# A change to a kernel

A Trainium2 kernel in raw Bass. Each change is traced through the code before it is run; then its result is given, and at the end why.

## The inputs

From the reference program:

~~~python
kernel_name = 'mk_prb_d2_jaxref_r8_8b8ce5'
~~~

The reference program's inputs, by name, type and shape:

~~~text
L0_attn_x: float32 [8, 512, 128]
L0_attn_w_qkv: float32 [384, 128]
L0_attn_b_qkv: float32 [384]
L0_attn_w_out: float32 [128, 128]
L0_attn_b_out: float32 [128]
L0_ffn_Ws1: float32 [128, 64]
L0_ffn_Ws2: float32 [64, 128]
L0_ffn_W1: float32 [8, 128, 64]
L0_ffn_W2: float32 [8, 64, 128]
L0_ffn_Wr: float32 [128, 8]
L1_attn_w_in: float32 [384, 128]
L1_attn_w_out: float32 [128, 128]
L1_attn_beta: float32 [16, 11]
L1_ffn_gamma_light: float32 [128]
L1_ffn_wq_light: float32 [128, 512]
L1_ffn_wkv_light: float32 [128, 1024]
L1_ffn_wo_light: float32 [512, 128]
L1_ffn_q_routing_token: float32 [128]
L1_ffn_kv_routing_token: float32 [128]
L1_ffn_gamma_heavy: float32 [128]
L1_ffn_wq_heavy: float32 [128, 512]
L1_ffn_wkv_heavy: float32 [1024, 128]
L1_ffn_wo_heavy: float32 [512, 128]
~~~

## The kernel

This version passes the check below. Parts that the changes do not touch are left out, as marked.

~~~python
import math
from contextlib import ExitStack
import concourse.bass as bass
from concourse import mybir
from concourse.alu_op_type import AluOpType as ALU
ACT = mybir.ActivationFunctionType
F32 = mybir.dt.float32
BF16 = mybir.dt.bfloat16
I32 = mybir.dt.int32
AX = mybir.AxisListType
P = 128
B, S, D = 8, 512, 128
T = S // P
# ... lines 14 to 22 left out
    def __init__(self, eng, sem, turn=0, per=0):
# ... lines 24 to 40 left out
class Mem:
# ... lines 42 to 45 left out
    def sem(self, name):
        sem = self.ctx.enter_context(self.nc.semaphore(self.phase + name))
        self.sems.append(sem.num)
# ... lines 49 to 54 left out
def setup(nc, g, w):
    with ExitStack() as ctx:
# ... lines 57 to 65 left out
        ps = g.ps
# ... lines 67 to 144 left out
        def _(dve):
# ... lines 146 to 160 left out
            for first in range(0, P, 32):
                quad = slice(first, first + 32)
                dve.tensor_copy(blk4[quad, :], g.blk[quad, quad]).then_inc(mb, 1)
            dve.wait_ge(mb, 4)
            for k in range(11):
                dve.tensor_scalar(g.mbeta[:, k, :], blk4[:], betac[:, k:k + 1], BETA_FACTOR[k], ALU.mult, ALU.mult).then_inc(mb, 1)
            dve.wait_ge(mb, 15)
            dve.wait_ge(moved, 7)
PRIME = 3
def upto(b, per, n):
# ... lines 171 to 182 stand in the diff
EXP_UNITS = ([[(h, 0, 0)] for h in range(4)] + [[(h, 1, 0), (h, 3, 3 * P)] for h in range(4)]
             + [[(h, 2, 0), (h + 1, 2, 2 * P)] for h in (0, 2)])
N_GRP = len(EXP_UNITS)
# ... lines 186 to 188 left out
QUAD_ENDS = (3, 7, 9)
QUADS = len(QUAD_ENDS)
N_PV = GROUPS * QUADS
def quad_of(u):
    grp, u = divmod(u, N_GRP)
    return grp * QUADS + next(q for q, end in enumerate(QUAD_ENDS) if u <= end)
# ... lines 195 to 201 stand in the diff
    if p1:
        put(L0_AT["v"], "v"), put(L0_AT["hidden"], "hidden"), put(L0_AT["logits"], "logits")
        first, end = L0_AT["max"]
        step = (end - first) / N_MAX
        for k in range(N_MAX):
            put(first + k * step, "max", k)
        for grp in range(GROUPS):
            last = first + ((grp + 1) * len(MAX_UNITS) - 1) * step
            put(last + L0_AT["parts"], "parts", grp)
            put(last + L0_AT["minus_max"], "minus_max", grp)
    if front:
        [put(u, "norm", n) for n, u in enumerate(L0_AT["norm"])]
        put(L0_AT["turn"], "turn")
        [put(u, "lay_out", n) for n, u in enumerate(L0_AT["lay_out"])]
        for n, u in enumerate(L0_AT["project"]):
            put(u, "project", n)
            for x, d in enumerate(L0_AT["split"]):
                put(u + d, "split", n, x)
    if p2:
        first, end = L0_AT["scores"]
        step = (end - first) / N_EXP
        for u in range(N_EXP):
            put(first + u * step, "scores", u)
            if u % N_GRP in QUAD_ENDS:
                put(first + (u + L0_AT["weigh"]) * step, "weigh", quad_of(u))
        for grp in range(GROUPS):
            put(first + (N_GRP * (grp + 1) + L0_AT["turn_out"]) * step, "turn_out", grp)
        put(L0_AT["out_turn"], "out_turn"), put(L0_AT["out_project"], "out_project")
    return [step for u in sorted(at) for step in at[u]]
def layer0(nc, g, w):
    with ExitStack() as ctx:
        m = Mem(nc, ctx, "l0_")
        ps = g.ps
# ... lines 235 to 258 left out
        (xn_made, turned, xnT_made, qk_proj, full_made, rest_made, second_made, split, stored, laid, laid_late,
         v_proj, v_made, h_proj, relu, squared, l_proj, l_made, scored, maxed, m_made, m_turned, mT_made, mlaid,
         st_made, exped, pv_done, OT_made, OT_turned, o_made, o_turned, oT_made, acc_made, x_made, x_bias, xnT_kept) = loop_sems = tuple(
# ... lines 262 to 278 left out
        def _(sp):
# ... lines 280 to 285 left out
            def turn(i, plan, a):
                for name, *idx in plan:
                    b = i + AHEAD[name]
                    n = idx[0] if idx else 0
                    if name == "minus_max":
                        sp.wait_ge(mT_made, upto(b, GROUPS, n + 1))
                        sp.dma_start(qS[1 - a][ROW_MAX:ROW_MAX + 3, 4 * n:4 * n + 4, :], mT[:]).then_inc(mlaid, 16)
                    elif name == "split" and idx[1] == 1:
                        sp.wait_ge(split, upto(b, 2, n + 1))
                        sp.wait_ge(laid, upto(b, 16 * LOADS, 0))
                        sp.wait_ge(laid_late, upto(b, 16 * LOADS, 0))
                        sp.dma_start(by_feature[n].rearrange("c p s -> p c s"), part[:, n, :, :]).then_inc(stored, 16)
                    elif name == "lay_out":
                        sp.wait_ge(stored, upto(b, 32, 32))
                        sp.sem_inc(held, 1)
                        sp.wait_ge(st_made, upto(b - 2, N_EXP, N_EXP // 2 * (n + 1)) if b >= 2 else 1)
                        half, landed = slice(n * H0 // 2, (n + 1) * H0 // 2), laid_late if n else laid
                        sp.dma_start(qS[a][ROW_MAX:ROW_MAX + 3, half, :], none[:].to_broadcast([3, H0 // 2, S])).then_inc(landed, 16)
                        for rows, side, parts in ((qS[a], 0, Q_PART), (kS[a], 1, K_PART)):
                            for r, c in enumerate(parts):
                                sp.dma_start(rows[HD0 * r:HD0 * r + HD0, half, :],
                                             by_feature[side, c].rearrange("(h d) s -> d h s", d=HD0)[:, half, :]).then_inc(landed, 16)
# ... lines 308 to 310 left out
        def _(pool):
# ... lines 312 to 321 left out
            def turn(i, plan, a):
                for name, *idx in plan:
                    b = i + AHEAD[name]
                    n = idx[0] if idx else 0
                    if name == "hidden":
                        pool.wait_ge(relu, upto(b, 1, 1))
                        pool.wait_ge(acc_made, upto(b - 1, 1, 0))
                        pool.tensor_tensor(h2[1 - a][:], hr[:], hr[:], ALU.mult).then_inc(squared, 1)
                    elif name == "norm" and n == 3:
                        pool.wait_ge(xn_made, upto(b, 1, 1))
                        x_b = g.xs[:, bass.ds(b * T, T), :]
                        pool.tensor_tensor(x_b, x_b, g.bo[:].rearrange("p (a d) -> p a d", a=1).to_broadcast([P, T, P]),
                                           ALU.add).then_inc(x_bias, 1)
                    elif name == "turn":
                        pool.wait_ge(xnT_made, upto(b, 1, 1))
                        pool.sem_inc(held, 1)
                        pool.tensor_copy(g.xnT_all[:, bass.ds(b * S, S)], xnT[:]).then_inc(xnT_kept, 1)
            pipelined(pool, turn, l0_plan)
        @block.tensor
        def _(pe):
            pe.wait_ge(v_set, 4)
            def turn(i, plan, a):
# ... lines 344 to 348 left out
                for name, *idx in plan:
                    b = i + AHEAD[name]
                    n = idx[0] if idx else 0
                    if name in EMPTIED:
                        for last, of, k in before:
                            sem, per = EMPTIED[last]
# ... lines 355 to 376 left out
                    elif name == "max":
# ... lines 378 to 391 left out
                        X = len(heads)
# ... lines 393 to 414 left out
                    elif name == "weigh":
# ... lines 416 to 422 left out
                        first = grp * N_GRP + (QUAD_ENDS[quad - 1] + 1 if quad else 0)
# ... lines 424 to 493 left out
        def _(dve):
            chains = {}
            def turn(i, plan, a):
                link = chains.setdefault(i < 0, Chain(dve, dch_pre if i < 0 else dch_post))
                for name, *idx in plan:
# ... lines 499 to 518 left out
                    elif name == "split" and idx[1] == 0:
                        dve.wait_ge(full_made, upto(b, 2, n + 1))
                        dve.wait_ge(split, upto(b, 2, n))
                        dve.tensor_tensor(rest[:], full[:], part[:, n, 0, :], ALU.subtract).then_inc(rest_made, 1)
                    elif name == "split":
                        dve.wait_ge(second_made, upto(b, 2, n + 1))
                        dve.tensor_tensor(part[:, n, 2, :], rest[:], part[:, n, 1, :], ALU.subtract).then_inc(split, 1)
                    elif name == "v":
                        dve.wait_ge(v_set, 4)
                        dve.wait_ge(v_proj, upto(b, 1, 1))
                        dve.wait_ge(pv_done, upto(b - 1, N_PV, 0))
# ... lines 530 to 538 left out
                    elif name == "max":
# ... lines 540 to 543 left out
                        dve.wait_ge(scored, upto(b, N_MAX, n + 1))
                        dve.tensor_reduce(mx[:, grp % 2, qt, heads[0]:heads[-1] + 1],
                                          ps[:, n % 2, 0:len(heads) * (qt + 1) * P].rearrange("p (h k) -> p h k", h=len(heads)),
                                          AX.X, ALU.max).then_inc(maxed, 1)
                    elif name == "parts":
# ... lines 549 to 553 left out
                        dve.tensor_tensor(mpart[:, :, 2, :], mrest[:], mpart[:, :, 1, :], ALU.subtract).then_inc(m_made, 1)
# ... lines 555 to 564 left out
                    elif name == "out_project":
# ... lines 566 to 568 left out
                        dve.tensor_tensor(x_b, ps[:, BANK_M, :].rearrange("p (t d) -> p t d", t=T), x_b,
                                          ALU.add).then_inc(x_made, 1)
            pipelined(dve, turn, l0_plan)
            dve.wait_ge(x_made, upto(B, 1, 0))
def gates(nc, g):
    N = B * T
    with ExitStack() as ctx:
# ... lines 576 to 579 left out
        topped, exped, dch, counted, summed, flagged = (m.sem(n) for n in "topped exped dch counted summed flagged".split())
        block = ctx.enter_context(nc.Block())
        @block.vector
        def _(dve):
# ... lines 584 to 587 left out
            dve.tensor_tensor(d[:, 0, :], top[:, :, 1], top[:, :, 0], ALU.subtract).then_inc(topped, 1)
            dve.wait_ge(exped, 1)
# ... lines 590 to 595 left out
            dve.tensor_reduce(total[:], g.gate[:], AX.XY, ALU.add).then_inc(counted, 1)
            dve.wait_ge(summed, 1)
# ... lines 598 to 600 left out
        def _(act):
            act.wait_ge(topped, 1)
            act.activation(d[:, 1, :], d[:, 0, :], ACT.Exp).then_inc(exped, 1)
# ... lines 604 to 610 left out
        def _(pe):
            pe.wait_ge(counted, 1)
            pe.matmul(g.ps[:, 0, 0:1], lhsT=g.ones[:], rhs=total[:], start=True, stop=True).then_inc(summed, 1)
def routed_experts(nc, g):
    with ExitStack() as ctx:
        m = Mem(nc, ctx, "ex_")
        ps = g.ps
# ... lines 618 to 622 left out
        (e_set, gate_copied, g_turned, gT_made, h_made, spread, relu_made, squared, gated, y_made, added) = (
            m.sem(n) for n in (
                "e_set gate_copied g_turned gT_made h_made spread relu_made squared gated y_made added").split())
# ... lines 626 to 638 left out
        def _(pe):
            with pe.If(pe.value_load(g.any_gate[0:1, 0:1]) > 0):
                pe.wait_ge(e_set, 2)
                with pe.Fori(0, B) as i:
# ... lines 643 to 647 left out
                    for c in range(4):
# ... lines 649 to 652 left out
                        pe.matmul(ps[:, 3 + c % 2, :], lhsT=esel[:, c, :, :], rhs=gT[:], start=True,
                                  stop=True).then_inc(spread, 1)
# ... lines 655 to 672 left out
        def _(dve):
            with dve.If(dve.value_load(g.any_gate[0:1, 0:1]) > 0):
                with dve.Fori(0, B) as i:
# ... lines 676 to 678 left out
                    for c in range(4):
                        dve.wait_ge(relu_made, i * 4 + c + 1)
                        dve.tensor_tensor(r2[:, c, :], r[:, c, :], r[:, c, :], ALU.mult).then_inc(squared, 1)
                        dve.wait_ge(spread, i * 4 + c + 1)
                        dve.wait_ge(squared, i * 4 + c + 2)
                        dve.tensor_tensor(r2[:, c, :], r2[:, c, :], ps[:, 3 + c % 2, :], ALU.mult).then_inc(gated, 1)
                    dve.wait_ge(y_made, i + 2)
                    x_b = g.xs[:, bass.ds(i * T, T), :]
                    dve.tensor_tensor(x_b, ps[:, 5, :].rearrange("p (t d) -> p t d", t=T), x_b, ALU.add).then_inc(added, 1)
# ... lines 688 to 690 left out
N_ITERS = 50
INNER = 7
OUTER = (N_ITERS - 1) // INNER
# ... lines 694 to 710 stand in the diff
    for k, step in enumerate(steps):
        for slot in slots[int(k * each):int((k + 1) * each)] if k < end else ():
            spread.extend(slot)
# ... lines 714 to 729 stand in the diff
    for w in range(T):
        for name, gap in GAPS.items():
            if windows and name == "project_out" and w < T - 1:
                steps.append(("scores", w + 1))
            if windows and (name, w) not in steps:
                steps.append((name, w))
            due += gap * each
            beside = [step for step in BESIDE.get((w, name), ()) if (norm if step[0] == "norm" else front)]
            while pieces and done < due - 1e-6:
                steps.append(pieces.pop(0))
                done += COST.get(steps[-1][0], 1)
# ... lines 741 to 751 stand in the diff
        m = Mem(nc, ctx, "l1_")
        ps = g.ps
        scale_all = m.sb("scale_all", [P, B, 3, T])
# ... lines 755 to 764 left out
        kvT = m.sb("kvT", [P, 11, 32])
        kvd = m.sb("kvd", [P, 11, 32])
# ... lines 767 to 788 left out
        var, rstd, norm, fine, tmp = (ob[:, 2, k * B * T:(k + 1) * B * T] for k in range(5))
# ... lines 790 to 797 left out
        (kblk_made, s_loaded, rmax_made, max_turned, row_made, max_spread, r_made, E_made, parted, summed, score_made, score_out, score_in,
         place_made, place_turned) = (m.sem(n) for n in (
             "kblk_made s_loaded rmax_made max_turned row_made max_spread r_made E_made parted summed score_made score_out score_in "
             "place_made place_turned").split())
# ... lines 802 to 812 stand in the diff
        all_xn, all_turned, all_xnT, s_proj, s_out, s_stored, scaled = (m.sem(n) for n in (
            "all_xn all_turned all_xnT s_proj s_out s_stored scaled").split())
        Y_COLS = slice(384, 512)
        PER = {"sum_keys": T, "cheb_out": 3, "cheb_project": 4, "local_q": 4, "local_k": 4, "local_v": 4}
        DONE = {"turn_xn": xn_turned, "turn_xr": xr_turned, "cheb_k": k_proj, "cheb_q": q_proj, "cheb_v": v_proj,
                "local_q": lq_proj, "local_k": lk_proj, "local_v": lv_proj, "sum_keys": kv_prod, "cheb_out": c_out,
# ... lines 819 to 828 stand in the diff
                continue
            if n == 0 or name.startswith("local"):
                opens.append((name, n))
                turning = (turning + 1) % 3
            bank_of[name, n] = 4 + turning
# ... lines 834 to 846 stand in the diff
                sp.sem_inc(sem, PRIME)
            for b in range(B):
                sp.wait_ge(s_out, b + 1)
                sp.dma_start(g.s_dram[:, b, :], s_rows[b]).then_inc(s_stored, 16)
            def turn(i, plan, a):
                for name, n in plan:
                    if name == "fetch":
                        sp.wait_ge(s_stored, 16 * B)
                        sp.dma_start(s[:], g.s_dram.rearrange("r b (e n) -> (r b e) n", e=8)).then_inc(s_loaded, 16)
                    elif name == "score":
                        sp.wait_ge(score_made, 1)
                        sp.dma_start(g.sc_dram.rearrange("r (e n) -> (r e) n", e=8), E[:]).then_inc(score_out, 16)
                        sp.wait_ge(score_out, 16)
                        sp.dma_start(sc[:], g.sc_dram).then_inc(score_in, 16)
# ... lines 861 to 869 left out
        def _(pe):
            for b in range(B + 1):
# ... lines 872 to 878 left out
                if b > 0:
                    pe.wait_ge(all_xnT, b)
                    if b > 4:
                        pe.wait_ge(s_out, b - 4)
# ... lines 883 to 892 stand in the diff
                        last[bank_of[name, n]] = (name, filling[name, n], i)
                for name, n in plan:
                    b = batch_of(i, name)
                    tok = slice(n * P, (n + 1) * P)
                    if name in DONE:
                        bank = bank_of[name, n]
                        mine = range(bank, bank + 4) if name == "cheb_out" else (bank,)
                        held = [last[k] for k in mine if k in last] if (name, n) in opens else []
                        for before in dict.fromkeys(piece for piece, _, _ in held):
# ... lines 902 to 929 left out
                    elif name == "sum_keys":
                        if n == 0:
# ... lines 932 to 934 left out
                            pe.wait_ge(tk_product, upto(b, 5, 5))
                        for first in range(0, P, 32):
                            heads = slice(first, first + 32)
                            ins = pe.matmul(ps[heads, bank, 0:11 * 32], lhsT=vc[:, n, heads], rhs=tk[:, :, n, heads],
                                            start=n == 0, stop=n == T - 1)
                    elif name == "cheb_out":
                        if n == 0:
                            pe.wait_ge(kvT_made, upto(b, 1, 1))
# ... lines 943 to 950 stand in the diff
                                heads = slice(32 * r, 32 * r + 32)
                                ins = pe.matmul(ps[32 * c:32 * c + 32, 4 + r, :], lhsT=kvd[heads, order, :], rhs=tq[heads, order, :],
                                                start=n == 0, stop=order + 4 > 10)
                    elif name == "cheb_project":
                        pe.wait_ge(ob_made, upto(b, 4, n + 1))
# ... lines 956 to 958 left out
                    if name in DONE:
                        ins.then_inc(DONE[name], 1)
                    if name == "scores":
# ... lines 962 to 969 left out
                        ins.then_inc(scored, 1)
                    elif name == "turned_scores":
                        pe.wait_ge(below_made, upto(b, T, n + 1))
# ... lines 973 to 975 left out
                        ins.then_inc(st_made, 1)
                    elif name == "weigh":
                        if n == 0:
                            pe.wait_ge(lv_made, upto(b, 4, 4))
                        pe.wait_ge(exped, upto(b, T, n + 1))
# ... lines 981 to 985 left out
                        ins.then_inc(pv_done, 1)
# ... lines 987 to 997 left out
                    elif name == "spread" and n == 0:
                        pe.wait_ge(rmax_made, 1)
                        pe.transpose(ps[0:1, 7, 0:P], col[:, MX:MX + 1], g.ident[:]).then_inc(max_turned, 1)
                    elif name == "spread":
# ... lines 1002 to 1008 stand in the diff
                        for t in range(T):
                            pe.transpose(ps[:, 7, t * ROUTES:(t + 1) * ROUTES], places[:, t * P:(t + 1) * P],
                                         g.ident[0:ROUTES, 0:ROUTES])
# ... lines 1012 to 1014 left out
            pipelined(pe, turn, l1_plan)
        @block.scalar
        def _(act):
# ... lines 1018 to 1028 left out
            def turn(i, plan, a):
                nxt = 1 - a
                for name, n in plan:
                    b = batch_of(i, name)
                    if name in DONE:
                        full = ps[:, bank_of[name, n], :]
                        if name not in ("sum_keys", "cheb_out", "cheb_project", "local_v"):
                            act.wait_ge(DONE[name], upto(b, PER.get(name, 1), n + 1))
# ... lines 1037 to 1049 left out
                    elif name == "cheb_v":
                        act.wait_ge(kv_prod, upto(b, T, 0))
                        act.copy(vc[:].rearrange("p t d -> p (t d)"), full).then_inc(vc_made, 1)
                    elif name == "local_q":
                        if n == 0:
                            act.wait_ge(s_stored, 16 * B)
                        act.wait_ge(scored, upto(b - 1, T, 0))
# ... lines 1057 to 1059 left out
                    elif name == "cheb_out" and n == 2:
                        act.wait_ge(c_out, upto(b, 3, 3))
                        act.wait_ge(c_proj, upto(b, 4, 0))
                        for r in range(4):
                            act.copy(ob[:, r, :], ps[:, 4 + r, :]).then_inc(ob_made, 1)
                    elif name == "keys" and n < 4:
                        if n == 0:
                            act.wait_ge(tk1, upto(b, 1, 1))
                            act.wait_ge(kv_prod, upto(b, T, 0))
                        else:
                            act.wait_ge(tk_squared, upto(b, 4, n))
                        if n == 2:
                            act.wait_ge(tk_product, upto(b, 5, 1))
                        square(key_tile, n, tk_squared)
                    elif name == "queries" and n < 4:
                        if n == 0:
                            act.wait_ge(tq1, upto(b, 1, 1))
                            act.wait_ge(c_out, upto(b, 3, 0))
                        else:
                            act.wait_ge(tq_squared, upto(b, 4, n))
                        if n == 2:
                            act.wait_ge(tq_product, upto(b, 5, 1))
                        square(query_tile, n, tq_squared)
                    elif name == "turned_scores":
                        act.wait_ge(st_made, upto(b, T, n + 1))
                        act.wait_ge(pv_done, upto(b, T, n))
                        act.activation(PT[:], ps[:, 0:2, :], ACT.Exp).then_inc(exped, 1)
                    elif name == "turn_out":
                        act.wait_ge(o_turned, upto(b, T, n + 1))
                        act.wait_ge(y_made, upto(b, T, n))
                        act.copy(oT[:], ps[:, 0, :]).then_inc(oT_made, 1)
                    elif name == "start":
                        act.wait_ge(r_made, 1)
# ... lines 1093 to 1099 stand in the diff
        def _(dve):
            first = Chain(dve, scaled)
            for n in range(B * T):
                ins = dve.bn_stats(st_all[:, n, :], g.xs[:, n, :])
            first(ins)
            for n in range(B * T):
                ins = dve.bn_aggr(mv_all[:, n, :], st_all[:, n, :])
            first(ins)
# ... lines 1108 to 1128 left out
            def turn(i, plan, a):
                nxt = 1 - a
                link = chains.setdefault(i < 0, Chain(dve, dch_pre if i < 0 else dch_post))
                for name, n in plan:
# ... lines 1133 to 1148 left out
                    elif name == "cheb_k":
                        dve.wait_ge(raw_made, upto(b, 2, 1))
                        dve.wait_ge(kv_prod, upto(b, T, 0))
                        dve.tensor_scalar(tk[:, 1, :, :].rearrange("p t d -> p (t d)"), raw[:, 1, :], 1.0, -1.0,
                                          ALU.min, ALU.max).then_inc(tk1, 1)
                    elif name == "cheb_q":
                        dve.wait_ge(raw_made, upto(b, 2, 2))
                        dve.wait_ge(c_out, upto(b, 3, 0))
                        dve.tensor_scalar(tq[:, 1, :], raw[:, 0, :], 1.0, -1.0, ALU.min, ALU.max).then_inc(tq1, 1)
                    elif name == "keys" and n > 0:
                        for x in ((0,), (1,), (2,), (3, 4))[n - 1]:
                            order, p, shift, q = PRODUCTS[x]
                            dve.wait_ge(tk_squared, upto(b, 4, p // 2 if order < 10 else 3))
                            dve.wait_ge(tk_product, upto(b, 5, min(x, 1)))
                            dve.scalar_tensor_tensor(key_tile(order), key_tile(p), shift, key_tile(q), ALU.add,
                                                     ALU.mult).then_inc(tk_product, 1)
                    elif name == "queries" and n > 0:
                        for x in ((0,), (1,), (2,), (3, 4))[n - 1]:
                            order, p, shift, q = PRODUCTS[x]
                            dve.wait_ge(tq_squared, upto(b, 4, p // 2 if order < 10 else 3))
                            dve.wait_ge(tq_product, upto(b, 5, min(x, 1)))
                            dve.scalar_tensor_tensor(query_tile(order), query_tile(p), shift, query_tile(q), ALU.add,
                                                     ALU.mult).then_inc(tq_product, 1)
                    elif name == "local_v":
                        dve.wait_ge(lv_proj, upto(b, 4, n + 1))
# ... lines 1174 to 1203 stand in the diff
                        dve.tensor_tensor(x_b, ps[:, bank_of[name, n], :].rearrange("p (t d) -> p t d", t=T), x_b,
                                          ALU.add).then_inc(cheb_added, 1)
                    elif name == "scores":
                        dve.wait_ge(scored, upto(b, T, n + 1))
                        dve.wait_ge(below_made, upto(b, T, n))
                        scores = ps[:, 0:2, :].rearrange("p b (c k) -> p (b c) k", c=4)
                        link(dve.tensor_reduce(mx[:], scores, AX.X, ALU.max))
                        dve.wait_ge(st_made, upto(b, T, n))
                        dve.tensor_tensor(below[:].rearrange("p b c k -> p (b c) k"), scores,
                                          mx[:].rearrange("p (h a) -> p h a", a=1).to_broadcast([P, HL, P]),
                                          ALU.subtract).then_inc(below_made, 1)
                    elif name == "weigh":
                        dve.wait_ge(pv_done, upto(b, T, n + 1))
# ... lines 1217 to 1224 left out
                    elif name == "project_out":
                        dve.wait_ge(y_made, upto(b, T, n + 1))
                        if n == 0:
                            dve.wait_ge(cheb_added, upto(b, 1, 1))
                        x_t = g.xs[:, bass.ds(b * T + n, 1), :]
                        dve.tensor_tensor(x_t, ps[:, 3, Y_COLS].rearrange("p (a d) -> p a d", a=1), x_t, ALU.add).then_inc(x_made, 1)
                    elif name == "fetch":
                        for rows, k in ((slice(0, P // 2), FETCH[0]), (slice(P // 2, P), FETCH[1])):
                            dve.memset(col[rows, NA1:NA1 + 1], math.log(S) - math.log(k)).then_inc(kblk_made, 1)
                            dve.tensor_scalar(kblk[rows, :], g.blk[rows, :], 1.0 / k, None, ALU.mult).then_inc(kblk_made, 1)
                    elif name == "spread" and n == 0:
                        dve.wait_ge(s_loaded, 16)
                        dve.tensor_reduce(col[:, MX:MX + 1], s[:], AX.X, ALU.max).then_inc(rmax_made, 1)
                    elif name == "spread":
                        dve.wait_ge(max_turned, 1)
                        link(dve.tensor_reduce(rmax[:], ps[0:1, 7, 0:P].rearrange("p (r e) -> p r e", e=8), AX.X, ALU.max))
                        dve.tensor_copy(row[:].rearrange("p (r e) -> p r e", e=8),
                                        rmax[:].rearrange("p (r a) -> p r a", a=1).to_broadcast([1, ROUTES, 8])).then_inc(row_made, 1)
                    elif name == "start":
                        dve.wait_ge(max_spread, 1)
                        dve.wait_ge(kblk_made, 4)
                        link(dve.tensor_scalar(neg_r, ps[:, 7, P:P + 1], col[:, NA1:NA1 + 1], -1.0, ALU.min, ALU.mult))
# ... lines 1247 to 1261 stand in the diff
                        link(dve.tensor_scalar(col[:, C:C + 1].bitcast(I32), bits, 0x7FFFFF, 0x3F800000, ALU.bitwise_and,
                                               ALU.bitwise_or))
                        link(dve.tensor_scalar(col[:, NA:NA + 1], exponent[:], 127.0, math.log(2.0), ALU.subtract, ALU.mult))
                        link(dve.tensor_tensor(neg_r, neg_r, col[:, NA:NA + 1], ALU.subtract))
                        dve.tensor_scalar(low[:], s[:], neg_r, CAP, ALU.add, ALU.min).then_inc(r_made, 1)
                    elif name == "score":
                        link(dve.reciprocal(col[:, RC:RC + 1], col[:, C:C + 1]))
                        dve.wait_ge(E_made, OUTER + 1)
                        dve.tensor_scalar(E[:], E[:], col[:, RC:RC + 1], 1.0, ALU.mult, ALU.min).then_inc(score_made, 1)
# ... lines 1271 to 1277 left out
                    elif name == "place" and n == 0:
# ... lines 1279 to 1281 left out
                        dve.tensor_scalar(places, places, -1.0, None, ALU.add).then_inc(place_made, 1)
                        link(dve.tensor_scalar(kept[:], sc[:], -1.0, 1.0, ALU.mult, ALU.add))
                        dve.tensor_tensor(kept[:], kept[:], sc[:], ALU.add).then_inc(place_made, 1)
                    elif name == "place":
                        dve.wait_ge(place_turned, 1)
                        link(dve.tensor_copy(g.place[:], ps[:, 7, 0:T * ROUTES].rearrange("p (t r) -> p t r", t=T)))
                        link(dve.tensor_copy(g.weight[:], ps[:, 7, P:P + T * ROUTES].rearrange("p (t r) -> p t r", t=T)))
                        link(dve.tensor_copy(g.xr[:, :, D].rearrange("p (b t) -> p b t", t=T),
                                             g.weight[:, :, 0:B].rearrange("p t b -> p b t")))
            pipelined(dve, turn, l1_plan)
# ... lines 1292 to 1298 stand in the diff
    mine = {"gather": front, "turn_xg": front, "turn_pick": front, "kept_q": front, "kept_k": front, "kept_v": front, "pick": pick}
    steps = [(name, int(n)) for name, n in (step.split() for step in order)]
    return [(name, n) for name, n in steps if mine.get(name, attend)]
def heavy(nc, g, out):
    HL, HDL = 8, 64
    NK, NQ = KEEP
    KT = NK // P
    with ExitStack() as ctx:
        m = Mem(nc, ctx, "hv_")
        ps = g.ps
        pick = m.sb("pick", [P, T, NK + NQ])
# ... lines 1310 to 1331 left out
        BANK = {fill: 6 + k % 2 for k, fill in enumerate(FILLS)}
        DONE = {"gather": (gathered, xg_made, 1), "turn_xg": (xg_turned, xgT_made, 1), "turn_pick": (pick_turned, pickT_made, 1),
# ... lines 1334 to 1342 left out
            def turn(i, plan, a):
                for name, n in plan:
                    b = batch_of(i, name)
                    if name == "scatter":
                        sp.wait_ge(x_made, upto(b, 1, 1))
                        sp.dma_start(out[bass.ds(b, 1)].rearrange("b (t p) d -> p (b t) d", p=P),
                                     g.xs[:, bass.ds(b * T, T), :]).then_inc(stored, 16)
# ... lines 1350 to 1356 left out
        def _(pe):
            def turn(i, plan, a):
                last = {} if i < 0 else {BANK["scatter", 0]: ("scatter", 0, i - 1)}
                for name, n in plan:
# ... lines 1361 to 1387 left out
                    elif name == "kept_k":
                        for c in range(2):
                            first = (2 * n + c) * P
# ... lines 1391 to 1399 left out
                    if name in DONE:
                        ins.then_inc(DONE[name][0], 1)
                    if name == "scores":
# ... lines 1403 to 1410 left out
                        ins.then_inc(scored, 1)
                    elif name == "turned_scores":
                        pe.wait_ge(below_made, upto(b, 2, n + 1))
# ... lines 1414 to 1417 left out
                        ins.then_inc(st_made, 1)
                    elif name == "weigh":
                        pe.wait_ge(exped, upto(b, 2, n + 1))
# ... lines 1421 to 1429 left out
                        ins.then_inc(pv_done, 1)
# ... lines 1431 to 1443 left out
        def _(act):
            def turn(i, plan, a):
                nxt = 1 - a
                for name, n in plan:
                    b = batch_of(i, name)
                    if name in ("gather", "turn_xg", "kept_q", "kept_k"):
                        done, _, per = DONE[name]
                        act.wait_ge(done, upto(b, per, n + 1))
                        full = ps[:, BANK[name, n], :]
                    if name == "gather":
                        act.wait_ge(xg_turned, upto(b, 1, 0))
                        act.wait_ge(v_made, upto(b, 2, 0))
                        kept = full[:, 0:(KT + 1) * (D + 1)].rearrange("p (c d) -> p c d", d=D + 1)
                        act.copy(wk[:], kept[:, 0:KT, D])
                        act.copy(xg[:].rearrange("p (c d) -> p c d", d=D), kept[:, :, 0:D]).then_inc(xg_made, 1)
                    elif name == "turn_xg":
                        act.wait_ge(v_proj, upto(b, 2, 0))
                        act.activation(xgT[:], full[:, 0:NK + NQ], ACT.Identity, bias=0.0, scale=g.gh[:]).then_inc(xgT_made, 1)
                    elif name == "kept_q":
                        act.wait_ge(scored, upto(b - 1, 2, 0))
                        act.mul(q[nxt][:], full.rearrange("p (c n) -> p c n", c=4), HDL ** -0.5).then_inc(q_made, 1)
                    elif name == "kept_k":
                        act.copy(k[nxt][:, 2 * n:2 * n + 2, :], full.rearrange("p (c n) -> p c n", c=2)).then_inc(k_made, 1)
                    elif name == "turned_scores":
                        act.wait_ge(st_made, upto(b, 2, n + 1))
                        act.wait_ge(pv_done, upto(b - 1, 2, n + 1))
                        act.activation(PT[:, n], ps[:, 2 * n:2 * n + 2, :], ACT.Exp).then_inc(exped, 1)
                    elif name == "turn_out":
                        act.wait_ge(o_turned, upto(b, 1, 1))
                        act.wait_ge(y_done, upto(b, 1, 0))
                        act.copy(oT[:], ps[:, 0, :]).then_inc(oT_made, 1)
                    elif name == "project_out":
                        act.wait_ge(y_done, upto(b, 1, 1))
                        act.wait_ge(scattered, upto(b, 1, 0))
                        act.copy(y[:], ps[:, 5, Y_COLS]).then_inc(y_made, 1)
            pipelined(act, turn, heavy_plan)
        @block.vector
        def _(dve):
            dve.wait_ge(ones_set, 2)
            chains = {}
            def turn(i, plan, a):
                nxt = 1 - a
                link = chains.setdefault(i < 0, Chain(dve, dch_pre if i < 0 else dch_post))
                for name, n in plan:
# ... lines 1488 to 1505 left out
                    elif name == "scores":
                        dve.wait_ge(scored, upto(b, 2, n + 1))
                        dve.wait_ge(below_made, upto(b - 1, 2, n + 1))
                        scores = ps[:, 2 * n:2 * n + 2, :].rearrange("p b (c k) -> p (b c) k", c=2)
# ... lines 1510 to 1536 left out
        self.ps = ctx.enter_context(nc.psum_tensor("ps", [P, 8, 512], F32))
# ... lines 1538 to 1544 left out
        self.mbeta = m.sb("mbeta", [P, 11, 32])
# ... lines 1546 to 1561 left out
        self.place = m.sb("place", [P, T, 2 * B])
# ... lines 1563 to 1596 left out
~~~

## The check

Each version is built for the chip and then run in the instruction-level simulator with its race detector on. The run must end, and the outputs must be finite and agree with the reference within bounds. A version can fail by a data race, a semaphore race, a deadlock, NaN or inf, wrong values, a read of memory that it has not written, or a refusal by the build. The simulator fills memory that was never written with NaN and refuses most reads of bytes that still belong to an earlier tile.

## Change 1, to the kernel above

~~~diff
--- before.py
+++ after.py
@@ -171,12 +171,8 @@
     value = b * per + n + PRIME
     return max(value, 1) if isinstance(value, int) else value
 def pipelined(eng, turn, plan):
-    turn(-2, plan(False, False, True), 0)
-    turn(-1, plan(False, True, True), 1)
-    for i in range(B - 2):
-        turn(i, plan(True, True, True), i % 2)
-    turn(B - 2, plan(True, True, False), 0)
-    turn(B - 1, plan(True, False, False), 1)
+    for i in range(-2, B):
+        turn(i, plan(i >= 0, -1 <= i < B - 1, i < B - 2, i), i % 2)
 MAX_UNITS = [(3, (h,)) for h in range(4)] + [(2, (h,)) for h in range(4)] + [(1, (0, 1)), (1, (2, 3)), (0, (0, 1, 2, 3))]
 GROUPS = H0 // 4
 N_MAX = GROUPS * len(MAX_UNITS)
@@ -195,7 +191,7 @@
 L0_AT = {"v": 1, "hidden": 3, "logits": 4.8, "max": (4, 47.5), "parts": 0.3, "minus_max": 2.92, "norm": (0.5, 2.5, 3.5, 4.6), "turn": 8.9,
          "lay_out": (26, 40.8), "project": (11.01, 18.9), "split": (1.54, 5), "weigh": 2.01, "scores": (-0.2, 40.5), "turn_out": 3.3,
          "out_turn": 46.1, "out_project": 48}
-def l0_plan(p2, p1, front):
+def l0_plan(p2, p1, front, i=None):
     at = {}
     def put(u, *step):
         at.setdefault(u, []).append(step)
@@ -694,17 +690,27 @@
 CAP = 80.0
 ROUTES = 2 * B
 PICKS = KEEP[0] // 8
-EARLY_PICKS = 14
-def routing_slots(front, second):
-    if front:
-        slots = [] if second else [["fetch 0"]] + [[]] * 6 + [["spread 0"], [], [], ["spread 1"], [], ["start 0"], []]
-        slots.append(["cut 0"])
-        for k in range(INNER):
-            slots.append([f"sum {k}", f"cut {k + 1}" if k < INNER - 1 else "rebase 0"])
-    elif second:
-        slots = [["score 0"], [], [], []] + [[f"pick {n}"] for n in range(EARLY_PICKS)]
+FILL_SLOTS = 5
+TURN_SLOTS = 11
+PICKED = {B - 3: 10, B - 2: 12, B - 1: PICKS - 22}
+def routing_slots(i):
+    cuts = []
+    for k in range(OUTER):
+        cuts.append([f"cut {k * INNER}"])
+        for n in range(k * INNER, (k + 1) * INNER):
+            cuts.append([f"sum {n}", f"cut {n + 1}" if n % INNER < INNER - 1 else f"rebase {k}"])
+    done = FILL_SLOTS + TURN_SLOTS * i
+    if i == -1:
+        slots = [["fetch 0"]] + [[]] * 6 + [["spread 0"], [], [], ["spread 1"], [], ["start 0"], []] + cuts[:FILL_SLOTS]
+    elif i < B - 3:
+        slots = cuts[done:done + TURN_SLOTS]
     else:
-        slots = [[f"pick {n}"] for n in range(EARLY_PICKS, PICKS)] + [["place 0"], ["place 1"]]
+        first = sum(count for turn, count in PICKED.items() if turn < i)
+        slots = [[f"pick {n}"] for n in range(first, first + PICKED[i])]
+        if i == B - 3:
+            slots = [["score 0"], [], [], []] + slots
+        elif i == B - 1:
+            slots += [["place 0"], ["place 1"]]
     return [[(name, int(n)) for name, n in (step.split() for step in slot)] for slot in slots]
 def over(steps, slots, end):
     spread, each = [], len(slots) / end
@@ -714,16 +720,16 @@
         spread.append(step)
     return spread if end < len(steps) else spread + [step for slot in slots[int(end * each):] for step in slot]
 FRONT = ([("turn_xn", 0), ("turn_xr", 0), ("cheb_k", 0), ("cheb_q", 0), ("cheb_v", 0)]
-         + [(name, c) for name in ("local_q", "local_k") for c in range(4)]
-         + [("sum_keys", t) for t in range(T)] + [("local_v", c) for c in range(3)] + [("cheb_out", n) for n in range(3)] + [("local_v", 3)]
+         + [("local_q", c) for c in range(4)] + [("local_k", 0), ("local_k", 1)] + [("sum_keys", t) for t in range(T)]
+         + [("kv", 0), ("local_k", 2), ("kv", 1), ("local_k", 3), ("kv", 2)] + [("local_v", c) for c in range(3)] + [("cheb_out", n) for n in range(3)] + [("local_v", 3)]
          + [("cheb_project", r) for r in range(4)])
-COST = {"sum_keys": 0.75, "cheb_project": 0.5}
+COST = {"sum_keys": 0.75, "cheb_project": 0.5, "kv": 0}
 GAPS = {"scores": 4, "turned_scores": 3, "weigh": 2, "turn_out": 2, "project_out": 0.4}
 BESIDE = {(0, "weigh"): [("keys", 0)], (0, "turn_out"): [("keys", 1), ("queries", 0)],
           (1, "scores"): [("keys", 2), ("queries", 1)], (1, "turned_scores"): [("keys", 3), ("queries", 2)],
           (1, "weigh"): [("keys", 4)], (1, "turn_out"): [("queries", 3)], (2, "scores"): [("queries", 4)],
           (3, "scores"): [("norm", 0)], (3, "turn_out"): [("norm", 1)]}
-def l1_plan(windows, front, norm):
+def l1_plan(windows, front, norm, i):
     pieces = list(FRONT) if front else []
     each = sum(COST.get(name, 1) for name, _ in FRONT) / (T * sum(GAPS.values()))
     steps, due, done = [], 0, 0
@@ -741,11 +747,9 @@
                 steps.extend(beside[:1])
                 beside = beside[1:]
             steps.extend(beside)
-    if not front:
-        return over(steps, routing_slots(False, False), len(steps)) if windows else steps
-    if not norm:
-        return over(steps, routing_slots(False, True), len(steps))
-    return over(steps, routing_slots(True, windows), steps.index(("cheb_out", 0)))
+    if i < -1:
+        return steps
+    return over(steps, routing_slots(i), steps.index(("cheb_out", 0)) if i < B - 3 else len(steps))
 def layer1(nc, g):
     HL, HDL = 8, 64
     with ExitStack() as ctx:
@@ -802,11 +806,11 @@
         NA, NA1, C, NEG_R, RC, MX = range(6)
         (xn_made, xr_made, xn_turned, xr_turned, xnT_made, xlT_made, k_proj, q_proj, v_proj, raw_made, vc_made,
          tq1, tk1, tq_squared, tk_squared, lq_proj, lk_proj, lv_proj, lq_made, lk_made, lv_made,
-         tk_product, tq_product, kv_prod, kvT_made, c_out, ob_made, c_proj, cheb_added, scored, below_made, st_made, exped, pv_done,
+         tk_product, tq_product, kv_prod, kv_copied, kvT_made, c_out, ob_made, c_proj, cheb_added, scored, below_made, st_made, exped, pv_done,
          o_made, o_turned, oT_made, y_made, x_made) = loop_sems = tuple(m.sem(n) for n in (
              "xn_made xr_made xn_turned xr_turned xnT_made xlT_made k_proj q_proj v_proj raw_made vc_made "
              "tq1 tk1 tq_squared tk_squared lq_proj lk_proj lv_proj lq_made lk_made lv_made "
-             "tk_product tq_product kv_prod kvT_made c_out ob_made c_proj cheb_added scored below_made st_made exped pv_done "
+             "tk_product tq_product kv_prod kv_copied kvT_made c_out ob_made c_proj cheb_added scored below_made st_made exped pv_done "
              "o_made o_turned oT_made y_made x_made").split())
         dve_held, pe_held, ones_set, dch_pre, dch_post = (m.sem(n) for n in (
             "dve_held pe_held ones_set dch_pre dch_post").split())
@@ -819,10 +823,10 @@
                 "cheb_project": c_proj}
         EMPTIED = {"turn_xn": (xnT_made, 1), "turn_xr": (xlT_made, 1), "cheb_k": (raw_made, 2), "cheb_q": (raw_made, 2),
                    "cheb_v": (vc_made, 1), "local_q": (lq_made, 4), "local_k": (lk_made, 4),
-                   "local_v": (lv_made, 4), "sum_keys": (kvT_made, 1), "cheb_out": (ob_made, 4),
+                   "local_v": (lv_made, 4), "sum_keys": (kv_copied, 1), "cheb_out": (ob_made, 4),
                    "cheb_project": (cheb_added, 1)}
         opens, bank_of, filling, turning = [], {}, {}, 0
-        for name, n in FRONT:
+        for name, n in (piece for piece in FRONT if piece[0] != "kv"):
             if name == "cheb_out":
                 opens += [(name, n)] if n == 0 else []
                 bank_of[name, n], turning = 4, 2
@@ -834,13 +838,11 @@
             filling[name, n] = 1 if name == "cheb_q" else 0 if name in ("sum_keys", "cheb_project") else n
         block = ctx.enter_context(nc.Block())
         def batch_of(i, name):
-            return i + (2 if name == "norm" else 1 if name in DONE or name in ("keys", "queries") else 0)
+            return i + (2 if name == "norm" else 1 if name in DONE or name in ("keys", "queries", "kv") else 0)
         def key_tile(order):
             return tk[:, order, :, :].rearrange("p t d -> p (t d)")
         def query_tile(order):
             return tq[:, order, :]
-        def cuts_before(i):
-            return (i + 1) * INNER
         @block.sync
         def _(sp):
             for sem in loop_sems:
@@ -883,10 +885,11 @@
                     pe.matmul(ps[0:2, 4 + (b - 1) % 4, :], lhsT=g.tok[:], rhs=xnT_all[b - 1], start=True, stop=True).then_inc(s_proj, 1)
             pe.wait_ge(s_out, B)
             pe.wait_ge(ones_set, 5)
+            summing = {}
             def turn(i, plan, a):
                 nxt = 1 - a
                 last = {}
-                for name, n in FRONT if i >= 0 else ():
+                for name, n in (piece for piece in FRONT if piece[0] != "kv") if i >= 0 else ():
                     if name == "cheb_out":
                         last.update({4 + r: (name, r, i) for r in range(4)})
                     else:
@@ -943,8 +946,11 @@
                             pe.wait_ge(tq1, upto(b, 1, 1))
                             pe.wait_ge(tq_squared, upto(b, 4, 4))
                             pe.wait_ge(tq_product, upto(b, 5, 5))
-                            if i < B - 2:
-                                pe.wait_ge(r_made, i + 3)
+                            sums = summing.get("last", 0)
+                            if sums % INNER == INNER - 1:
+                                pe.wait_ge(r_made, sums // INNER + 2)
+                            else:
+                                pe.wait_ge(parted, sums + 2)
                             pe.sem_inc(pe_held, 1)
                         for c, order in enumerate(range(4 * n, min(4 * n + 4, 11))):
                             for r in range(4):
@@ -1002,7 +1008,8 @@
                         pe.wait_ge(row_made, 1)
                         pe.matmul(ps[:, 7, P:P + 1], lhsT=row[:], rhs=g.ones[0:1, 0:1], start=True, stop=True).then_inc(max_spread, 1)
                     elif name == "sum":
-                        pe.wait_ge(parted, cuts_before(i) + n + 1)
+                        pe.wait_ge(parted, n + 1)
+                        summing["last"] = n
                         pe.matmul(ps[:, 7, 0:1], lhsT=kblk[:], rhs=part[:], start=True, stop=True).then_inc(summed, 1)
                     elif name == "place" and n == 1:
                         pe.wait_ge(place_made, 2)
@@ -1093,7 +1100,7 @@
                         act.activation(col[:, C:C + 1], col[:, NA:NA + 1], ACT.Exp)
                         act.activation(E[:], low[:], ACT.Exp).then_inc(E_made, 1)
                     elif name == "rebase":
-                        act.wait_ge(r_made, i + 3)
+                        act.wait_ge(r_made, n + 2)
                         act.activation(E[:], low[:], ACT.Exp).then_inc(E_made, 1)
             pipelined(act, turn, l1_plan)
         @block.vector
@@ -1174,30 +1181,37 @@
                         dve.wait_ge(pv_done, upto(b - 1, T, 0))
                         dve.tensor_copy(lv[nxt][:, n, :, 0:HDL],
                                         ps[:, bank_of[name, n], :].rearrange("p (h d) -> p h d", h=HL)).then_inc(lv_made, 1)
-                    elif name == "sum_keys" and n == T - 1:
-                        dve.wait_ge(kv_prod, upto(b, T, T))
-                        dve.wait_ge(c_out, upto(b, 3, 0))
+                    elif name == "kv":
                         def k(order):
                             return kvT[:, order, :]
                         def shared(order, times):
                             return kvT[:, order:order + 1, :].to_broadcast([P, times, 32])
                         evens, middle, extra, s_even = kvT[:, 2:9:2, :], kvT[:, 5:8:2, :], kvx[:, 0, :], kvx[:, 1, :]
-                        link(dve.tensor_copy(kvT[:], ps[:, bank_of[name, n], 0:11 * 32].rearrange("p (n d) -> p n d", n=11)))
-                        dve.tensor_tensor(evens, evens, shared(0, 4), ALU.subtract)
-                        dve.scalar_tensor_tensor(middle, middle, 4.0, shared(1, 2), ALU.mult, ALU.subtract)
-                        link(dve.scalar_tensor_tensor(k(9), k(9), 2.0, k(3), ALU.mult, ALU.subtract))
-                        link(dve.tensor_tensor(k(10), k(10), k(4), ALU.subtract))
-                        link(dve.scalar_tensor_tensor(k(10), k(10), 2.0, k(2), ALU.mult, ALU.subtract))
-                        link(dve.tensor_tensor(kvT[:], kvT[:], g.mbeta[:], ALU.mult))
-                        dve.tensor_tensor(extra, k(5), k(7), ALU.add)
-                        dve.scalar_tensor_tensor(k(3), k(9), -0.5, k(3), ALU.mult, ALU.add)
-                        link(dve.tensor_reduce(s_even, evens.rearrange("p n d -> p d n"), AX.X, ALU.add))
-                        dve.scalar_tensor_tensor(k(1), extra, -0.25, k(1), ALU.mult, ALU.add)
-                        dve.tensor_tensor(k(0), k(0), s_even, ALU.subtract)
-                        dve.scalar_tensor_tensor(k(2), k(10), -0.5, k(2), ALU.mult, ALU.add)
-                        link(dve.tensor_tensor(k(4), k(4), k(10), ALU.subtract))
-                        link(dve.scalar_tensor_tensor(k(0), k(10), 1.5, k(0), ALU.mult, ALU.add))
-                        dve.transpose(kvd[:].rearrange("p n d -> p (n d)"), kvT[:].rearrange("p n d -> p (n d)")).then_inc(kvT_made, 1)
+                        if n == 0:
+                            dve.wait_ge(kv_prod, upto(b, T, T))
+                            dve.wait_ge(kvT_made, upto(b, 1, 0))
+                            sums = ps[:, bank_of["sum_keys", 0], 0:11 * 32].rearrange("p (n d) -> p n d", n=11)
+                            dve.tensor_copy(kvT[:], sums).then_inc(kv_copied, 1)
+                            dve.wait_ge(kv_copied, upto(b, 1, 1))
+                            dve.tensor_tensor(evens, evens, shared(0, 4), ALU.subtract)
+                            dve.scalar_tensor_tensor(middle, middle, 4.0, shared(1, 2), ALU.mult, ALU.subtract)
+                            link(dve.scalar_tensor_tensor(k(9), k(9), 2.0, k(3), ALU.mult, ALU.subtract))
+                        elif n == 1:
+                            link(dve.tensor_tensor(k(10), k(10), k(4), ALU.subtract))
+                            link(dve.scalar_tensor_tensor(k(10), k(10), 2.0, k(2), ALU.mult, ALU.subtract))
+                            link(dve.tensor_tensor(kvT[:], kvT[:], g.mbeta[:], ALU.mult))
+                        else:
+                            dve.tensor_tensor(extra, k(5), k(7), ALU.add)
+                            dve.scalar_tensor_tensor(k(3), k(9), -0.5, k(3), ALU.mult, ALU.add)
+                            link(dve.tensor_reduce(s_even, evens.rearrange("p n d -> p d n"), AX.X, ALU.add))
+                            dve.scalar_tensor_tensor(k(1), extra, -0.25, k(1), ALU.mult, ALU.add)
+                            dve.tensor_tensor(k(0), k(0), s_even, ALU.subtract)
+                            dve.scalar_tensor_tensor(k(2), k(10), -0.5, k(2), ALU.mult, ALU.add)
+                            link(dve.tensor_tensor(k(4), k(4), k(10), ALU.subtract))
+                            link(dve.scalar_tensor_tensor(k(0), k(10), 1.5, k(0), ALU.mult, ALU.add))
+                            dve.wait_ge(c_out, upto(b, 3, 0))
+                            dve.transpose(kvd[:].rearrange("p n d -> p (n d)"),
+                                          kvT[:].rearrange("p n d -> p (n d)")).then_inc(kvT_made, 1)
                     elif name == "cheb_project" and n == 3:
                         dve.wait_ge(c_proj, upto(b, 4, 4))
                         x_b = g.xs[:, bass.ds(b * T, T), :]
@@ -1247,15 +1261,15 @@
                         dve.tensor_scalar(col[:, NA:NA + 1], col[:, NA1:NA1 + 1], neg_r, CAP, ALU.add, ALU.min)
                         dve.tensor_scalar(low[:], s[:], neg_r, CAP, ALU.add, ALU.min).then_inc(r_made, 1)
                     elif name == "cut":
-                        if n == 0:
-                            dve.wait_ge(E_made, i + 2)
+                        if n % INNER == 0:
+                            dve.wait_ge(E_made, n // INNER + 1)
                             c = col[:, C:C + 1]
                         else:
-                            dve.wait_ge(summed, cuts_before(i) + n)
+                            dve.wait_ge(summed, n)
                             c = ps[:, 7, 0:1]
                         dve.tensor_scalar(low[:], E[:], c, 0.0, ALU.min, ALU.add, accum_out=part[:]).then_inc(parted, 1)
                     elif name == "rebase":
-                        dve.wait_ge(summed, cuts_before(i) + INNER)
+                        dve.wait_ge(summed, (n + 1) * INNER)
                         link(dve.tensor_copy(col[:, RC:RC + 1], ps[:, 7, 0:1]))
                         bits = col[:, RC:RC + 1].bitcast(I32)
                         dve.tensor_scalar(exponent[:], bits, 23, None, ALU.logical_shift_right)
@@ -1292,7 +1306,7 @@
             dve.wait_ge(x_made, upto(B, T, 0))
 FILLS = [("gather", 0), ("turn_pick", 0), ("turn_xg", 0), ("kept_q", 0), ("kept_k", 0), ("kept_k", 1), ("kept_v", 0), ("kept_v", 1),
          ("scatter", 0)]
-def heavy_plan(attend, front, pick):
+def heavy_plan(attend, front, pick, i):
     order = ["scores 0", "scores 1", "gather 0", "turn_pick 0", "turn_xg 0", "turned_scores 0", "turned_scores 1",
              "pick 0", "kept_q 0", "weigh 0", "weigh 1", "kept_k 0", "kept_k 1", "turn_out 0", "kept_v 0",
              "project_out 0", "kept_v 1", "scatter 0"]
~~~

### Trace

1. The hunks in order.
- `pipelined`: one loop over `range(-2, B)`; each plan receives `i`; parity is `i % 2`.
- `l0_plan`, `heavy_plan`: signature only.
- `routing_slots`: the cut/sum chain is cut into 5 slots at turn -1 and 11 per later turn; picks move to turns 5, 6, 7.
- `FRONT`, `COST`: `sum_keys` moves before `local_k` 2 and 3; zero-cost pieces `kv 0..2` are added.
- `l1_plan`: calls `over` with the new slots; the end is the index of `cheb_out 0` when i < B - 3.
- Semaphores: `kv_copied` is added; `EMPTIED["sum_keys"]` uses it; bank assignment skips `kv`.
- PE: `summing`; the wait before `cheb_out` (banks 4 to 7); the `parted` wait of `sum`.
- ACT: `rebase` waits `r_made` n + 2.
- DVE: the `kv` work on `kvT`, `kvx`, `kvd` in three parts; `cut` and `rebase` counts.

2. Pipeline flags. i=-2 gives (F,F,T); i=-1 gives (F,T,T); 0..5 give (T,T,T); 6 gives (T,T,F); 7 gives (T,F,F). Parities are 0,1,0,...,1. These equal the removed calls.

3. Slot totals. Each of the 7 outer groups has 1 + 7 = 8 slots, 56 in all. Turn -1 takes 5; turns 0..3 take 5:16, 16:27, 27:38, 38:49; turn 4 takes 49:60, which holds 7. All 56 are covered before `score 0` at turn 5. Picks are 10 + 12 + (PICKS - 22).

4. Counts. `cut n` raises `parted` to n+1; `sum n` waits n+1 and raises `summed` to n+1; `cut n+1` waits `summed` n+1. `rebase k` waits (k+1)*7 and raises `r_made` to k+2, and ACT waits k+2 and raises `E_made` to k+2. `cut 7` waits `E_made` 2, given by `rebase 0`. `score` waits 8, given by `rebase 6`. The counts agree.

5. Bank 7. After turn -1 the last sum is 3, so `cheb_out 0` waits `parted` 5, which is `cut 4`, the reader of that sum. When the last sum is 48, 48 % 7 = 6 and the wait is `r_made` 8, which is `rebase 6`. A later `sum` follows `cheb_project 3` on PE, which waited for `ob_made` of all four banks. These accesses are ordered.

6. `kv` pieces. `tensor_copy(kvT[:], sums).then_inc(kv_copied, 1)` follows `kv_prod` and `kvT_made` of the previous batch, and its wait is upto(b,1,1). `kv_copied` is in `loop_sems`, so SP primes it with 3. Parts 0 and 1 end in `link`. `kvd` is overwritten only after `c_out` of the previous batch. The bank of `sum_keys` is 4, next taken by `local_v 0`, whose listed owner's semaphore is `kv_copied`. No hazard is left there.

7. Does `over` drop a slot, and where does each slot land? The step order with windows on is needed. `each` in `l1_plan` is 25/45.6 = 0.54825. Dues in w=0 are 2.193, 3.838, 4.934, 6.031, 6.25; in w=1 they are 8.443, 10.088, 11.184, 12.281, 12.5. The loop puts a piece first and one `beside` entry after it:
- 0 scores 0; 1-3 turn_xn, turn_xr, cheb_k; 4 turned_scores 0; 5 cheb_q; 6 weigh 0; 7 cheb_v; 8 keys 0
- 9 turn_out 0; 10 local_q 0; 11 keys 1; 12 local_q 1; 13 queries 0; 14 scores 1; 15 project_out 0
- 16 local_q 2; 17 keys 2; 18 local_q 3; 19 queries 1; 20 turned_scores 1; 21 local_k 0; 22 keys 3; 23 local_k 1; 24 queries 2
- 25 weigh 1; then done = 11 < 11.184, so 26 is `sum_keys 0`, and 27 is `keys 4`.
Continuing: 28 turn_out 1, 29 sum_keys 1, 30 queries 3, 31 scores 2, 32 project_out 1, 33 sum_keys 2, 34 queries 4, 35 sum_keys 3, 36 kv 0, 37 local_k 2, 38 turned_scores 2, 39 kv 1, 40 local_k 3, 41 kv 2, 42 local_v 0, 43 weigh 2, 44 local_v 1, 45 turn_out 2, 46 local_v 2, 47 scores 3, 48 project_out 2, 49 `cheb_out 0`. The end is 49.
Products at the end: the error of 49 * (11/49) is at most 49 * 2^-56, below the half-ulp 2^-50 at 11, so it rounds to 11. 49 * (7/49) misses 7 by 14 * 2^-55, below the half-ulp 2^-51, so it rounds to 7. For turn -1, 19/33 rounds upward and the product is 19. No slot is dropped.

8. `sum_keys 0` now stands before `keys 4` in the plan. PE at `sum_keys 0` executes `pe.wait_ge(tk_product, upto(b, 5, 5))`, and the fourth and fifth products come from DVE's `keys 4` (the `(3, 4)` entry). That alone is harmless: DVE has nothing to do at `sum_keys 0` and walks on to `keys 4`. The question is whether a `[sum n, cut n+1]` slot can fall between steps 26 and 27. A slot falls before step 27 when int(27*each) < int(28*each).

9. Turns 0 to 3, each = 11/49: 27*11/49 = 6.06 and 28*11/49 = 6.29. No slot there; the neighbouring one is before step 26 (5.84 to 6.06), ahead of `sum_keys 0`. Turn -1 has no windows, `keys 4` is step 19 and `sum_keys 0` is step 18: 19*19/33 = 10.94, 20*19/33 = 11.52, so slot 10, `spread 1`, is between. DVE's `spread 1` waits `max_turned`, produced by PE at the earlier `spread 0`; it waits on nothing behind `sum_keys 0`. This closes.

10. Turn 4, each = 7/49 = the double nearest 1/7, which is 1/7 - (2/7)*2^-55. 27*each = 3.857. 28*each = 4 - 2^-52 exactly, the midpoint between 4 - 2^-51 and 4, and ties go to even, so it is 4.0. Hence `slots[3:4]` is inserted before step 27. That slot is `cuts[52]` = `sum 45`, `cut 46`. The plan reads: `sum_keys 0`, `sum 45`, `cut 46`, `keys 4`.

11. The cycle at turn 4, batch 5:
- PE stops at `sum_keys 0` on `tk_product` upto(5,5,5) = 33; the three earlier groups of this batch give only 31.
- `sum 45` is behind it on PE, so `summed` stays at 45.
- DVE reaches `cut 46`: 46 % 7 = 4, so it executes `dve.wait_ge(summed, n)` with 46 and stops.
- `keys 4`, the only source of the missing products, is behind `cut 46` on DVE.
Both engines execute their waits in program order, and apart from SP's priming of `tk_product` with 3, which these counts include, no other engine increments `tk_product` or `summed` in the printed code. The left-out lines before the `tk_product` wait could only add waits.

12. The remaining places: picks at turns 5 to 7 use end = len(steps), where `over` appends any remainder. The `pick` lines are left out; nothing printed contradicts them, and they come after turn 4 anyway.

13. Weighing: bank 7, the semaphore counts and the `kv` split hold. The circular wait between PE (`sum_keys 0`) and DVE (`cut 46`) in turn 4 follows from fixed program order on every schedule, and no earlier fault was found. The forecast is a deadlock.

Verdict before the run: it deadlocks (chance of passing: 4 in 100).

### Result

The version deadlocked.

~~~text
DeadlockException: Deadlock detected!
simulate(): machine quiescent with 41 timeline(s) still parked — deadlock:
  core 0 I-11162: parked on SemWait { wait: SyncWait { sync_type: semaphore, id: 224, ant_name: Some("l1_o_turned"), wait_mode: sem_ge_imm, wait_value: Some(21), wait_reg: None }, receive_overhead_ns: 4 }
  core 0 I-12497: parked on SemWait { wait: SyncWait { sync_type: semaphore, id: 182, ant_name: Some("l1_summed"), wait_mode: sem_ge_imm, wait_value: Some(46), wait_reg: None }, receive_overhead_ns: 7 }
  core 0 I-13123: parked on SemWait { wait: SyncWait { sync_type: semaphore, id: 96, ant_name: Some("barrier_Pool_Activation_PE_DVE_SP_gather"), wait_mode: sem_ge_imm, wait_value: Some(4), wait_reg: None }, receive_overhead_ns: 8 }
  core 0 I-8039: parked on SemWait { wait: SyncWait { sync_type: semaphore, id: 183, ant_name: Some("l1_score_made"), wait_mode: sem_ge_imm, wait_value: Some(1), wait_reg: None }, receive_overhead_ns: 0 }
  core 0 I-9678: parked on SemWait { wait: SyncWait { sync_type: semaphore, id: 209, ant_name: Some("l1_tk_product"), wait_mode: sem_ge_imm, wait_value: Some(33), wait_reg: None }, receive_overhead_ns: 29 }
[cut]
~~~

## Trying a fix

Steps 10 and 11 found this fault. The cut message shows it: I-12497 is `cut 46` parked on `l1_summed` 46, and I-9678 is `sum_keys 0` parked on `l1_tk_product` 33. A repair must place `keys 4` before `sum_keys 0`, so that no slot can separate them.

~~~diff
--- before.py
+++ after.py
@@ -727,6 +727,6 @@
 GAPS = {"scores": 4, "turned_scores": 3, "weigh": 2, "turn_out": 2, "project_out": 0.4}
 BESIDE = {(0, "weigh"): [("keys", 0)], (0, "turn_out"): [("keys", 1), ("queries", 0)],
-          (1, "scores"): [("keys", 2), ("queries", 1)], (1, "turned_scores"): [("keys", 3), ("queries", 2)],
-          (1, "weigh"): [("keys", 4)], (1, "turn_out"): [("queries", 3)], (2, "scores"): [("queries", 4)],
+          (1, "scores"): [("keys", 2), ("queries", 1)], (1, "turned_scores"): [("keys", 3), ("queries", 2), ("keys", 4)],
+          (1, "turn_out"): [("queries", 3)], (2, "scores"): [("queries", 4)],
           (3, "scores"): [("norm", 0)], (3, "turn_out"): [("norm", 1)]}
 def l1_plan(windows, front, norm, i):
~~~

`keys 4` becomes step 25, `weigh 1` 26 and `sum_keys 0` 27, so `sum 45` and `cut 46` precede `sum_keys 0` in turn 4. Its inputs come from the earlier `keys 1` and `keys 2`. The counts before `cheb_out 0` stay 49 and 33, so no slot is dropped. The remaining risk is a fault in the later, unreached turns, above all in the left-out `pick` lines; the printed waits there agree. Chance of passing: 85 in 100.

The patched version passed the check.

The run confirms that the deadlock is gone and that no later fault fails the check; the patched version was not run on a chip. The patch cures the cycle. It changes some order: `keys 4` now precedes `weigh 1` on DVE. Because `over` places slots by step number, the slot before step 26 in turns 0 to 3 now also precedes `weigh 1`, and in turn 4 `sum 45` now precedes `sum_keys 0` on PE. "no slot can separate them" is false: a slot falls between `keys 4` and `sum_keys 0` in each of turns -1 to 4 (`spread 1` in turn -1, `sum 45` and `cut 46` in turn 4). This is harmless, because `keys 4` now stands ahead of the slot on DVE and the slot ahead of `sum_keys 0` on PE. "must place" is too strong, since slots placed so that no `sum` and `cut` pair falls between `sum_keys 0` and `keys 4` would also break this cycle.

## Why change 1 failed

The deciding rule comes from the code: each engine runs its waits in program order, so a wait needs its producer free of everything behind that wait. Before the change, `sum_keys 0` came after all of `local_k`; the piece at `(1, "weigh")` was `local_k 2`, and the printed `tk_product` wait on PE belongs to `sum_keys` (the lines of `local_k` on PE are left out). A chip would hang too (not run); the Trainium skill's page on debugging hangs lists unsatisfiable semaphore waits as a cause.

The trace in hindsight. The forecast before the first run was right. Steps 8 to 11 hold and decided it; step 10 is the decisive one. The `o_turned` wait for 21 is batch 4, `turn_out 1`, behind PE, so it is a consequence. The clearing of the `kv` split and bank 7 was not settled by the failing run, which stopped in turn 4; the patched version keeps both and passes. Step 12 rested on left-out `pick` lines, and that run, which goes through turns 5 to 7, showed no fault in them.

To carry over. When pieces are reordered in a plan that several in-order engines walk, and other steps are interleaved by a rounded fraction, check each turn's landing places for a chain of waits, over two or more engines, that leads from a wait back to itself. Compute products that fall near an integer in floating point.
